# A change to a kernel

A Trainium2 kernel in Tile for eight cores. Each change is traced through the code before it is run; then its result is given, and at the end why.

## The inputs

From the reference program:

~~~python
kernel_name = 'mk_prb_d1_jaxref_r8_7c9216'
~~~

The reference program's inputs, by name, type and shape, before any split over the cores:

~~~text
L0_attn_x: bfloat16 [1, 2048, 256]
L0_attn_Wqkv: bfloat16 [768, 256]
L0_attn_Wout: bfloat16 [256, 256]
L0_ffn_gate_w: bfloat16 [32, 256]
L0_ffn_w11: bfloat16 [32, 128, 256]
L0_ffn_w33: bfloat16 [32, 128, 256]
L0_ffn_w22: bfloat16 [32, 256, 128]
L0_ffn_sw1: bfloat16 [256, 256]
L0_ffn_sw2: bfloat16 [256, 256]
L0_ffn_sw3: bfloat16 [256, 256]
~~~

## The kernel

This version passes the check below. Lines that stand in the diff are not repeated here, as marked.

~~~python
import ml_dtypes
import numpy as np
import concourse.bass as bass
from concourse import mybir
G8 = [list(range(8))]
BF = mybir.dt.bfloat16
F32 = mybir.dt.float32
ALU = mybir.AluOpType
ACTF = mybir.ActivationFunctionType
SH = ("core_a", "core_b", "hbm")
def input_shard_spec():
    return {
        "L0_attn_x": (None, SH, None),
        "L0_attn_Wout": (None, SH),
        "L0_ffn_w11": (SH, None, None),
        "L0_ffn_w33": (SH, None, None),
        "L0_ffn_w22": (SH, None, None),
        "L0_ffn_sw1": (SH, None),
        "L0_ffn_sw3": (SH, None),
        "L0_ffn_sw2": (None, SH),
    }
def _tables():
    inv = 1.0 / 10000.0 ** (np.arange(0, 16, 2, dtype=np.float32) / 16)
    pos = np.arange(2048, dtype=np.float32)
    ang = np.outer(pos, inv)
    ang = np.concatenate([ang, ang], axis=-1)
    cos, sin = np.cos(ang).T, np.sin(ang).T
    sin = sin * np.where(np.arange(16) % 2 == 0, -1.0, 1.0)[:, None]
    rope = np.stack([cos, sin], axis=1).reshape(16, 2, 8, 256).transpose(2, 0, 1, 3)
# ... lines 30 to 35 stand in the diff
    x, out = ins["L0_attn_x"], outs[0]
    small_np, rope_np = _tables()
    small_d = nc.inline_tensor(small_np, name="small_tab")
    rope_d = nc.inline_tensor(rope_np, name="rope_tab")
    cT_all = nc.dram_tensor("cT_all", [4, 2048], BF)
    m_d = nc.dram_tensor("m_d", [2, 16, 128], BF)
    from contextlib import ExitStack
    from itertools import count
    uid = count()
    ET = mybir.EngineType
    with ExitStack() as es:
        sb = es.enter_context(tc.sbuf_pool(name="sb", bufs=1))
        wk = es.enter_context(tc.sbuf_pool(name="wk", bufs=4))
        pp = es.enter_context(tc.sbuf_pool(name="pp", bufs=6))
        psS = es.enter_context(tc.psum_pool(name="psS", bufs=2))
        psA = es.enter_context(tc.psum_pool(name="psA", bufs=1))
        psG = es.enter_context(tc.psum_pool(name="psG", bufs=3))
        es.enter_context(tc.manual_schedule(engines={ET.PE, ET.Activation, ET.DVE, ET.Pool, ET.SP}))
        x_own = sb.tile([128, 2, 256], BF, name="x_own")
        ident_t = sb.tile([128, 128], BF, name="ident")
        ident = ident_t[:]
        wqk = sb.tile([128, 2, 2, 256], BF, name="wqk")
        wa = sb.tile([96, 256], BF, name="wa")
        wv = sb.tile([32, 256], BF, name="wv")
        wc = sb.tile([128, 2, 64], BF, name="wc")
        w11 = sb.tile([128, 4, 256], BF, name="w11")
        w33 = sb.tile([128, 4, 256], BF, name="w33")
        w22 = sb.tile([128, 4, 2, 128], BF, name="w22")
        rope = sb.tile([128, 2, 256], BF, name="rope")
        wqk_d = ins["L0_attn_Wqkv"].rearrange("(a s h d) c -> a s d h c", a=3, h=2, d=16)
        nc.sync.dma_start(out=x_own[:], in_=x[0].rearrange("(n p) d -> p n d", p=128))
        nc.scalar.dma_start(out=ident, in_=small_d[:, :])
        for a in (1, 0):
            for h in range(2):
                nc.sync.dma_start(out=wqk[:, a, h, :], in_=wqk_d[a, :, :, h, :])
        nc.scalar.dma_start(out=wa[64:96], in_=ins["L0_ffn_gate_w"][:, :])
        pid = nc.sync.partition_id()
        nc.sync.dma_start(out=rope[:], in_=rope_d[bass.ds(pid, 1)].rearrange("o p (a f) -> (o p) a f", a=2))
# ... lines 74 to 82 stand in the diff
        Wst = sb.tile([128, 256], BF, name="Wst")
        ones = sb.tile([128, 128], BF, name="ones")
        nc.vector.memset(ones[:], 1.0)
        Vaug = sb.tile([128, 16, 2, 17], BF, name="Vaug")
# ... lines 87 to 95 stand in the diff
            nc.vector.bn_stats(out=st[:, n, :], in_=x_own[:, n, :])
        for n in range(2):
            nc.vector.bn_aggr(out=mv[:, n, :], in_=st[:, n, :])
        veps = sb.tile([128, 2], F32, name="veps")
        nc.vector.tensor_scalar(veps[:], mv[:, :, 1], 1e-5, None, ALU.add)
        negm = sb.tile([128, 2], F32, name="negm")
# ... lines 102 to 110 stand in the diff
                xn[:, n, :], x_own[:, n, :], mv[:, n, 0:1], rstd[:, n : n + 1], ALU.subtract, ALU.mult
            )
        tpr = psA.tile([128, 2, 256], BF, name="tpr", tag="A")
        for k in range(2):
            for n in range(2):
                nc.tensor.transpose(tpr[:, k, n * 128 : n * 128 + 128], x_own[:, n, k * 128 : k * 128 + 128], ident)
        xT_own = sb.tile([128, 2, 256], BF, name="xT_own")
# ... lines 118 to 153 stand in the diff
            cp = wk.tile([128, 2, 256], BF, name="cp", tag="cp", bufs=2)
# ... lines 155 to 172 stand in the diff
        waT = sb.tile([128, 2, 96], BF, name="waT")
        nc.scalar.copy(waT[:], tpa[:])
        lg = psA.tile([128, 3, 32], F32, name="lg", tag="A")
        for n in range(2):
            for k in range(2):
                nc.tensor.matmul(lg[:, n, :], xT_own[:, k, n * 128 : n * 128 + 128], waT[:, k, 64:96], start=k == 0, stop=k == 1)
        for k in range(2):
            nc.tensor.matmul(lg[:, 2, :], ones[:], waT[:, k, 64:96], start=k == 0, stop=k == 1)
        gsum = sb.tile([128, 32], F32, name="gsum")
        nc.vector.tensor_copy(gsum[:], lg[:, 2, :])
        z = sb.tile([128, 2, 32], F32, name="z")
        for n in range(2):
            nc.vector.scalar_tensor_tensor(z[:, n, :], gsum[:], negm[:, n : n + 1], lg[:, n, :], ALU.mult, ALU.add)
        for n in range(2):
            nc.vector.tensor_scalar(z[:, n, :], z[:, n, :], rstd[:, n : n + 1], None, ALU.mult)
        sg = sb.tile([128, 2, 32], F32, name="sg")
        nc.scalar.activation(sg[:], z[:], ACTF.Tanh, scale=0.5)
        gm = sb.tile([128, 2, 8], F32, name="gm")
        nc.vector.tensor_reduce(gm[:], z[:].rearrange("p n (g e) -> p n g e", e=4), mybir.AxisListType.X, ALU.max)
        tpb = psG.tile([128, 2, 32], BF, name="tpb", tag="G")
        for k in range(2):
            nc.tensor.transpose(tpb[:, k, :], wv[:, k * 128 : k * 128 + 128], ident_t[0:32, 0:32])
        WvT = sb.tile([128, 2, 32], BF, name="WvT")
        nc.scalar.copy(WvT[:], tpb[:])
        m8 = sb.tile([128, 2, 8], F32, name="m8")
        pen = sb.tile([128, 2, 8], F32, name="pen")
        zm = sb.tile([128, 2, 32], F32, name="zm")
        m6 = sb.tile([128, 2, 8], F32, name="m6")
        wsel = sb.tile([128, 2, 32], F32, name="wsel")
        wsum = sb.tile([128, 2], F32, name="wsum")
        wrec = sb.tile([128, 2], F32, name="wrec")
        cw = sb.tile([128, 2, 32], BF, name="cw")
        for n in range(2):
            nc.vector.max(out=m8[:, n, :], in_=gm[:, n, :])
        for n in range(2):
            nc.vector.tensor_scalar(pen[:, n, :], gm[:, n, :], m8[:, n, 3:4], -1e30, ALU.is_lt, ALU.mult)
        nc.vector.tensor_tensor(
            zm[:].rearrange("p n (g e) -> p (n g) e", e=4),
            z[:].rearrange("p n (g e) -> p (n g) e", e=4),
            pen[:].rearrange("p n g -> p (n g)").unsqueeze(2).to_broadcast([128, 16, 4]),
            ALU.add,
        )
        for n in range(2):
            nc.vector.max(out=m6[:, n, :], in_=zm[:, n, :])
        nc.vector.tensor_scalar(sg[:], sg[:], 0.5, 0.5, ALU.mult, ALU.add)
        for n in range(2):
            nc.vector.scalar_tensor_tensor(
                wsel[:, n, :], zm[:, n, :], m6[:, n, 5:6], sg[:, n, :], ALU.is_ge, ALU.mult, accum_out=wsum[:, n : n + 1]
            )
        nc.vector.reciprocal(wrec[:], wsum[:])
        for n in range(2):
            nc.vector.tensor_scalar(cw[:, n, :], wsel[:, n, :], wrec[:, n : n + 1], 1.25, ALU.mult, ALU.mult)
        w11T = sb.tile([128, 4, 2, 128], BF, name="w11T")
        w33T = sb.tile([128, 4, 2, 128], BF, name="w33T")
        w22T = sb.tile([128, 4, 256], BF, name="w22T")
        for w, wt, eng in ((w11, w11T, nc.scalar.copy), (w33, w33T, nc.scalar.copy)):
            t8 = psS.tile([128, 4, 2, 128], BF, name="t8", tag="S")
            for e in range(4):
                for k in range(2):
# ... lines 232 to 254 stand in the diff
            for k in range(2):
                for j in range(4):
                    nc.tensor.matmul(ps[32 * j : 32 * j + 32, :], waT[:, k, c0 : c0 + 32], xch(j, k), start=k == 0, stop=k == 1)
        tpw = psG.tile([32, 256], BF, name="tpw", tag="G")
        for n in range(2):
# ... lines 260 to 275 stand in the diff
        nc.vector.tensor_tensor(hs[:], a1s[:], us[:], ALU.mult)
        for j in range(4):
            nc.sync.dma_start(out=stack[32:64, 512 * j : 512 * j + 512], in_=hs[32 * j : 32 * j + 32, :])
        H = sb.tile([128, 4, 2048], BF, name="H")
        def gu(m):
            j, e = m // 4, m % 4
            g = psG.tile([128, 512], F32, name="g", tag="G")
            u = psG.tile([128, 512], F32, name="u", tag="G")
            for k in range(2):
                nc.tensor.matmul(g[:], w11T[:, e, k, :], xch(j, k), start=k == 0, stop=k == 1)
            for k in range(2):
                nc.tensor.matmul(u[:], w33T[:, e, k, :], xch(j, k), start=k == 0, stop=k == 1)
            return m, g, u
        def tanh(un):
            m, g, u = un
            th = wk.tile([128, 512], BF, name="th", tag="th")
            nc.scalar.activation(th[:], g[:], ACTF.Tanh, scale=0.5)
            return m, g, u, th
        def gate(un):
            m, g, u, th = un
            a1 = wk.tile([128, 512], BF, name="a1", tag="a1")
            nc.vector.scalar_tensor_tensor(a1[:], th[:], 1.0, g[:], ALU.add, ALU.mult)
            a2 = wk.tile([128, 512], BF, name="a2", tag="a2")
            nc.vector.tensor_tensor(a2[:], a1[:], u[:], ALU.mult)
            return m, a2
        def hmul(un):
            m, a2 = un
            j, e = m // 4, m % 4
            sl = slice(512 * j, 512 * j + 512)
            nc.gpsimd.tensor_tensor(H[:, e, sl], a2[:], cbc[:, e, sl], ALU.mult)
        def qk(j, kts):
            tiles = []
            for s, kt in enumerate(kts):
                c0 = 128 * max(0, kt - 4 * j)
                S = psS.tile([128, 2, 512], F32, name="S", tag="S")
                tiles.append((kt, c0, S))
            for h in range(2):
                for s, (kt, c0, S) in enumerate(tiles):
                    b = s * 64 + h * 32
                    nc.tensor.matmul(
                        S[:, h, c0:512],
                        KR[b : b + 32, kt * 128 : kt * 128 + 128],
                        QR[b : b + 32, 512 * j + c0 : 512 * j + 512],
                        start=True,
# ... lines 320 to 331 stand in the diff
                        pattern=[[0, 2], [1, 128]],
                        compare_op=ALU.is_ge,
                        fill=0.0,
                        base=0,
                        channel_multiplier=-1,
                    )
                res.append((kt, P))
            return res
        def pv(j, ps, acc):
            for kt, P in ps:
                for qt in range(max(0, kt - 4 * j), 4):
                    for h in range(2):
                        nc.tensor.matmul(
                            acc[:, qt, h, 0:17],
                            P[:, h, qt * 128 : qt * 128 + 128],
                            Vaug[:, kt, h, :],
                            start=kt == 0 and qt == 0 and h == 0,
                            stop=kt == 4 * j + 3 and h == 1,
                            skip_group_check=True,
                        )
        good = sb.tile([128, 4, 4, 2], F32, name="good")
        def norm(j, acc, q0, q1):
            n = q1 - q0
            rec = wk.tile([128, n, 2], F32, name="rec", tag="rec", bufs=2)
            nc.vector.reciprocal(rec[:], acc[:, q0:q1, :, 16])
            on = wk.tile([128, n, 2, 16], BF, name="on", tag="on", bufs=2)
            nc.vector.tensor_tensor(
                on[:].rearrange("p a h d -> p (a h) d"),
                acc[:, q0:q1, :, 0:16].rearrange("p a h d -> p (a h) d"),
                rec[:].rearrange("p a h -> p (a h)").unsqueeze(2).to_broadcast([128, 2 * n, 16]),
                ALU.mult,
            )
            return on
        def check(j, acc, q0, q1):
            ge = wk.tile([128, q1 - q0, 2], F32, name="ge", tag="ge", bufs=2)
            nc.vector.tensor_scalar(ge[:], acc[:, q0:q1, :, 16], SUM_LO, None, ALU.is_ge)
            nc.vector.scalar_tensor_tensor(
                good[:, j, q0:q1], acc[:, q0:q1, :, 16], SUM_HI, ge[:], ALU.is_le, ALU.mult
            )
        def flip(j, on, q0, q1):
            tO = psG.tile([32, 512], BF, name="tO", tag="G")
            n = q1 - q0
            for qt in range(n):
                nc.tensor.transpose(tO[:, qt * 128 : qt * 128 + 128], on[:, qt].rearrange("p h d -> p (h d)"), ident)
            nc.vector.tensor_copy(stack[0:32, 512 * j + 128 * q0 : 512 * j + 128 * q1], tO[:, 0 : 128 * n])
        parts = {}
        def ymoe(t, y, first=True):
            for e in range(4):
                nc.tensor.matmul(
                    y, H[:, e, 128 * t : 128 * t + 128], w22T[:, e, :],
                    start=e == 0 and first, stop=False, skip_group_check=True,
                )
        def part_of(j):
            if j not in parts:
                parts[j] = sb.tile([128, 1024], BF, name=f"part{j}_{next(uid)}")
            return parts[j]
        def yend(t, n, y):
            j = t // 4
            for i in range(n):
                nc.tensor.matmul(
                    y[:, i, :], stack[:, 128 * (t + i) : 128 * (t + i) + 128], Wst[:],
                    start=False, stop=i == n - 1, skip_group_check=True,
                )
            return j, 256 * (t % 4)
        def yout(t, n, y):
            j, c = yend(t, n, y)
            nc.vector.scalar_tensor_tensor(
                part_of(j)[:, c : c + 256 * n],
                x_all[:, t // 2, t % 2 : t % 2 + n].rearrange("p n d -> p (n d)"),
                0.125,
                y[:, 0:n].rearrange("p n d -> p (n d)"),
                ALU.mult,
                ALU.add,
            )
        def ytile(t):
# ... lines 407 to 413 stand in the diff
            red = sb.tile([16, f], BF, name=f"red{j}_{t0}_{next(uid)}")
            fin = sb.tile([128, f], BF, name=f"fin{j}_{t0}_{next(uid)}")
            with tc.collective(replica_groups=G8, shared_outs=[red[:], fin[:]], shared_ins=[pslice], sems=2) as cc:
                inc = cc.remote_dma_broadcast_einops(
                    red[:], pslice, remote_sem=cc.sems[0], reduce="R (S q) f -> S q f", op=ALU.add
                )
                yield
                inc2 = cc.remote_dma_broadcast_einops(fin[:], red[:], remote_sem=cc.sems[1], repeat="R q f -> S (R q) f")
# ... lines 422 to 446 stand in the diff
        flips = []
        exs = []
        ylast = {}
        def ypre(t2):
            ylast[t2] = psG.tile([128, 2, 256], F32, name="yl", tag="G")
            for n in range(2):
                t = 12 + 2 * t2 + n
                nc.tensor.matmul(
                    ylast[t2][:, n, :], ident8[:], x_all[:, t // 2, t % 2, :],
                    start=n == 0, stop=False, skip_group_check=True,
                )
                ymoe(t, ylast[t2][:, n, :], first=False)
        def drain(q):
            while q:
                for _ in q.pop(0):
# ... lines 462 to 467 stand in the diff
            if prev is not None:
                pj, pps, pkt = prev
                if pkt == 1:
                    acc = psA.tile([128, 4, 2, 32], F32, name="acc", tag="A")
                pv(pj, pps, acc)
                if pkt == 4 * pj + 3:
                    done = (pj, 0, 4)
                elif pkt == 13:
                    done = (3, 0, 2)
            ps = expo(j, tiles)
            if un is not None:
                hmul(gate(un))
                un = None
            if done is not None:
                dj, q0, q1 = done
                on = norm(dj, acc, q0, q1)
                check(dj, acc, q0, q1)
                flips.append((gi if dj == 3 else gi + 1, dj, on, q0, q1))
            if flips and flips[0][0] <= gi:
                _, fj, fo, q0, q1 = flips.pop(0)
                flip(fj, fo, q0, q1)
            for t in Y_AT.get(gi, []):
                ytile(t)
                if t % 4 == 3:
                    exs.append(exchange(t // 4))
            if gi == 1:
                with tc.collective(replica_groups=G8, shared_outs=[x_all[:]], sems=1) as cc:
                    inc = cc.remote_dma_broadcast_einops(
                        x_all[:], x_own[:], remote_sem=cc.sems[0], repeat="R p n d -> S p R n d"
                    )
# ... lines 498 to 513 stand in the diff
        nc.vector.tensor_reduce(gmin[:], good[:].rearrange("p a b c -> p (a b c)"), mybir.AxisListType.X, ALU.min)
        flip(3, on, 2, 4)
        gtp = psG.tile([1, 128], BF, name="gtp", tag="G")
        nc.tensor.transpose(gtp[:], gmin[:], ident)
        yend(14, 2, ylast[1])
# ... lines 519 to 552 stand in the diff
        nc.vector.tensor_scalar(flag[:], gm1[:], 0.5, None, ALU.is_lt)
        unsafe = nc.values_load(flag[0:1, 0:1], min_val=0, max_val=1)
        with tc.If(unsafe > 0):
            mneg = sb.tile([128, 128], F32, name="mneg")
            nc.gpsimd.memset(mneg[:], 0.0)
            nc.gpsimd.affine_select(
                mneg[:], mneg[:], pattern=[[-1, 128]], compare_op=ALU.is_ge, fill=-1e30, base=0, channel_multiplier=1
            )
            mall = sb.tile([128, 16, 2, 4], F32, name="mall")
            mrow = sb.tile([128, 2, 16], BF, name="mrow")
            nc.vector.memset(mall[:], -3e38)
            for i in range(16):
                for c in range(i // 4 + 1):
                    w = min(512, 128 * (i + 1) - 512 * c)
                    S = psS.tile([128, 2, 512], F32, name="S", tag="S")
                    for h in range(2):
                        nc.tensor.matmul(
                            S[:, h, 0:w],
                            QR[32 * h : 32 * h + 16, 128 * i : 128 * i + 128],
                            KR[32 * h : 32 * h + 16, 512 * c : 512 * c + w],
                            start=True,
                            stop=True,
                        )
                    if c == i // 4:
                        nc.vector.tensor_tensor(
                            S[:, :, w - 128 : w],
                            S[:, :, w - 128 : w],
                            mneg[:].unsqueeze(1).to_broadcast([128, 2, 128]),
                            ALU.add,
                        )
                    nc.vector.tensor_reduce(mall[:, i, :, c], S[:, :, 0:w], mybir.AxisListType.X, ALU.max)
            nc.vector.tensor_reduce(
                mrow[:].rearrange("p h i -> p i h"), mall[:], mybir.AxisListType.X, ALU.max
            )
            nc.vector.tensor_scalar(mrow[:], mrow[:], -1.0, None, ALU.mult)
            mT = psG.tile([16, 2, 128], BF, name="mT", tag="G")
            for h in range(2):
                nc.tensor.transpose(mT[:, h, :], mrow[:, h, :], ident)
            mTs = sb.tile([16, 2, 128], BF, name="mTs")
            nc.vector.tensor_copy(mTs[:], mT[:])
            nc.sync.dma_start(out=m_d[:, :, :].rearrange("h i q -> i h q"), in_=mTs[:])
            for s in range(2):
                for h in range(2):
                    b = 64 * s + 32 * h + 16
                    nc.sync.dma_start(out=QR[b : b + 1, :], in_=m_d[h : h + 1].rearrange("o i q -> o (i q)"))
            parts.clear()
            for j in range(4):
                acc = psA.tile([128, 4, 2, 32], F32, name="acc", tag="A")
                for i in range(2 * j + 2):
                    kts = [2 * i, 2 * i + 1]
                    pv(j, expo(j, qk(j, kts)), acc)
# ... lines 604 to 608 stand in the diff
~~~

## The check

Each version is built for the chip and then run in the instruction-level simulator with its race detector on. The run must end, and the outputs must be finite and agree with the reference within bounds. A version can fail by a data race, a semaphore race, a deadlock, NaN or inf, wrong values, a read of memory that it has not written, or a refusal by the build. The simulator fills memory that was never written with NaN and refuses most reads of bytes that still belong to an earlier tile. Tile gives a tile its slot at its first write; tiles of one tag take their slots in the order in which the code first writes them, while other ready work may be reordered; a deadlock over slots is found when the kernel is built.

## Change 1, to the kernel above

~~~diff
--- before.py
+++ after.py
@@ -30,6 +30,7 @@
     rope = np.tile(rope.reshape(8, 1, 16, 512), (1, 8, 1, 1)).reshape(8, 128, 512)
     b = ml_dtypes.bfloat16
     return np.eye(128, dtype=np.float32).astype(b), rope.astype(b)
+ONE_PAIR = float(np.frombuffer(b"\x80\x3f\x80\x3f", dtype=np.float32)[0])
 SUM_LO, SUM_HI = 1e-28, 1e30
 def kernel(tc, ins, outs):
     nc = tc.nc
@@ -74,9 +75,6 @@
         nc.sync.dma_start(out=wv[:], in_=ins["L0_attn_Wqkv"][bass.ds(pid * 32 + 512, 32), :])
         nc.sync.dma_start(out=wa[0:32], in_=ins["L0_ffn_sw1"][:, :])
         nc.sync.dma_start(out=wa[32:64], in_=ins["L0_ffn_sw3"][:, :])
-        nc.sync.dma_start(out=w22[:], in_=ins["L0_ffn_w22"].rearrange("e (p two) i -> p e two i", two=2))
-        nc.sync.dma_start(out=wc[:, :, 0:32], in_=ins["L0_attn_Wout"].rearrange("(k p) e -> p k e", p=128))
-        nc.sync.dma_start(out=wc[:, :, 32:64], in_=ins["L0_ffn_sw2"].rearrange("(k p) e -> p k e", p=128))
         mhalf = sb.tile([128, 2], F32, name="mhalf")
         nc.gpsimd.memset(mhalf[:], -0.5)
         stack = sb.tile([128, 2048], BF, name="stack")
@@ -87,9 +85,11 @@
         nc.vector.memset(Vaug[:, :, :, 16:17], 1.0)
         KR = sb.tile([128, 2048], BF, name="KR")
         QR = sb.tile([128, 2048], BF, name="QR")
-        nc.vector.memset(KR[:], 1.0)
+        nc.vector.memset(KR[:].bitcast(F32), ONE_PAIR)
         nc.gpsimd.dma_start(out=w11[:], in_=ins["L0_ffn_w11"].rearrange("e i d -> i e d"))
         nc.gpsimd.dma_start(out=w33[:], in_=ins["L0_ffn_w33"].rearrange("e i d -> i e d"))
+        nc.gpsimd.dma_start(out=w22[:], in_=ins["L0_ffn_w22"].rearrange("e (p two) i -> p e two i", two=2))
+        nc.gpsimd.memset(QR[:].bitcast(F32), 0.0)
         st = sb.tile([128, 2, nc.vector.BN_STATS_DIM], F32, name="st")
         mv = sb.tile([128, 2, 2], F32, name="mv")
         for n in range(2):
@@ -102,9 +102,9 @@
         nc.vector.tensor_scalar(negm[:], mv[:, :, 0], -1.0, None, ALU.mult)
         ident8 = sb.tile([128, 128], BF, name="ident8")
         nc.vector.tensor_scalar(ident8[:], ident, 0.125, None, ALU.mult)
+        sel = sb.tile([128, 16], BF, name="sel")
         rstd = sb.tile([128, 2], F32, name="rstd")
         nc.gpsimd.tensor_tensor(rstd[:], veps[:], mhalf[:], ALU.pow)
-        nc.gpsimd.memset(QR[:], 0.0)
         xn = sb.tile([128, 2, 256], BF, name="xn")
         for n in range(2):
             nc.vector.tensor_scalar(
@@ -118,36 +118,45 @@
         nc.scalar.copy(xT_own[:], tpr[:])
         WT = sb.tile([128, 2, 2, 2, 128], BF, name="WT")
         WS = sb.tile([128, 2, 2, 2, 128], BF, name="WS")
-        for a in (1, 0):
-            tq = psS.tile([128, 2, 2, 128], BF, name="tq", tag="S")
-            for h in range(2):
-                for k in range(2):
-                    nc.tensor.transpose(tq[:, k, h, :], wqk[:, a, h, k * 128 : k * 128 + 128], ident)
-            nc.scalar.copy(WT[:, a], tq[:])
-            sw = WS[:, a].rearrange("p k h (i two) -> p (k h i) two", two=2)
-            sr = tq[:].rearrange("p k h (i two) -> p (k h i) two", two=2)
+        xnT_own = sb.tile([128, 2, 2, 128], BF, name="xnT_own")
+        xnT = sb.tile([128, 2, 8, 2, 128], BF, name="xnT")
+        x_all = sb.tile([128, 8, 2, 256], BF, name="x_all")
+        def wq_half(a, tq, h):
+            for k in range(2):
+                nc.tensor.transpose(tq[:, k, h, :], wqk[:, a, h, k * 128 : k * 128 + 128], ident)
+        def swapped(a, eng):
+            sw, sr = (W[:, a].rearrange("p k h (i two) -> p (k h i) two", two=2) for W in (WS, WT))
             for r in range(2):
-                nc.scalar.copy(sw[:, :, r], sr[:, :, 1 - r])
-        tp = psG.tile([128, 2, 256], BF, name="tpx", tag="G")
-        for k in range(2):
-            for n in range(2):
-                nc.tensor.transpose(tp[:, k, n * 128 : n * 128 + 128], xn[:, n, k * 128 : k * 128 + 128], ident)
-        xnT_own = sb.tile([128, 2, 256], BF, name="xnT_own")
-        nc.vector.tensor_copy(xnT_own[:], tp[:])
-        xnT = sb.tile([128, 8, 2, 256], BF, name="xnT")
-        x_all = sb.tile([128, 8, 2, 256], BF, name="x_all")
-        with tc.collective(replica_groups=G8, shared_outs=[xnT[:]], sems=1) as cc:
-            inc = cc.remote_dma_broadcast_einops(xnT[:], xnT_own[:], remote_sem=cc.sems[0], repeat="R p k t -> S p R k t")
-            cc.wait_inc(cc.sems[0], inc, acquire=[xnT[:]])
+                eng(sw[:, :, r], sr[:, :, 1 - r])
+        def xn_half(n):
+            tp = psG.tile([128, 2, 128], BF, name="tpx", tag="G")
+            for k in range(2):
+                nc.tensor.transpose(tp[:, k, :], xn[:, n, k * 128 : k * 128 + 128], ident)
+            nc.vector.tensor_copy(xnT_own[:, n], tp[:])
+        tq1 = psS.tile([128, 2, 2, 128], BF, name="tq", tag="S")
+        wq_half(1, tq1, 0)
+        xn_half(0)
+        wq_half(1, tq1, 1)
+        xn_half(1)
+        nc.scalar.copy(WT[:, 1], tq1[:])
+        tq0 = psS.tile([128, 2, 2, 128], BF, name="tq", tag="S")
+        wq_half(0, tq0, 0)
+        wq_half(0, tq0, 1)
+        nc.scalar.copy(WT[:, 0], tq0[:])
+        swapped(1, nc.vector.tensor_copy)
+        swapped(0, nc.vector.tensor_copy)
         Kown = sb.tile([128, 2, 256], BF, name="Kown")
         Qown = sb.tile([128, 2, 256], BF, name="Qown")
         for a, dst in ((1, Kown), (0, Qown)):
-            pa = [psS.tile([128, 2, 256], F32, name=f"pa{r}", tag="S") for r in range(2)]
+            if a:
+                pa = [psS.tile([128, 2, 256], F32, name=f"pa{r}", tag="S") for r in range(2)]
+            else:
+                pa = [psG.tile([128, 2, 256], F32, name=f"pb{r}", tag="G") for r in range(2)]
             for r, W in ((0, WT), (1, WS)):
                 for h in range(2):
                     for k in range(2):
                         nc.tensor.matmul(
-                            pa[r][:, h, :], W[:, a, k, h, :], xnT_own[:, k, :], start=k == 0, stop=k == 1
+                            pa[r][:, h, :], W[:, a, k, h, :], xnT_own[:, :, k, :], start=k == 0, stop=k == 1
                         )
             t1 = wk.tile([128, 2, 256], BF, name="t1", tag="rt", bufs=2)
             t2 = wk.tile([128, 2, 256], BF, name="t2", tag="rt2", bufs=2)
@@ -155,18 +164,34 @@
             cb, sb_ = (rope[:, i, :].unsqueeze(1).to_broadcast([128, 2, 256]) for i in range(2))
             nc.scalar.copy(cp[:], pa[0][:])
             nc.vector.tensor_tensor(t1[:], cp[:], cb, ALU.mult)
-            nc.vector.tensor_tensor(t2[:], pa[1][:], sb_, ALU.mult)
+            if a:
+                nc.vector.tensor_tensor(t2[:], pa[1][:], sb_, ALU.mult)
+            else:
+                cp2 = wk.tile([128, 2, 256], BF, name="cp2")
+                nc.scalar.copy(cp2[:], pa[1][:])
+                nc.vector.tensor_tensor(t2[:], cp2[:], sb_, ALU.mult)
             nc.vector.tensor_tensor(dst[:], t1[:], t2[:], ALU.add)
-        with tc.collective(replica_groups=G8, shared_outs=[KR[:], QR[:]], sems=1) as cc:
-            inc = 0
-            for own, dst in ((Kown, KR), (Qown, QR)):
+        with tc.collective(replica_groups=G8, shared_outs=[xnT[:], KR[:], QR[:]], sems=4) as cc:
+            incs = [
+                cc.remote_dma_broadcast_einops(
+                    xnT[:, n], xnT_own[:, n], remote_sem=cc.sems[n], repeat="R p k t -> S p R k t"
+                )
+                for n in range(2)
+            ]
+            for n in range(2):
+                cc.wait_inc(cc.sems[n], incs[n], acquire=[xnT[:, n]])
+            incs = []
+            for i, (own, dst) in enumerate(((Kown, KR), (Qown, QR))):
+                inc = 0
                 for h in range(2):
                     for s in range(2):
                         b = 64 * s + 32 * h
                         inc += cc.remote_dma_broadcast_einops(
-                            dst[b : b + 16, :], own[:, h, :], remote_sem=cc.sems[0], rearrange="R (S d) t -> S d (R t)"
+                            dst[b : b + 16, :], own[:, h, :], remote_sem=cc.sems[2 + i], rearrange="R (S d) t -> S d (R t)"
                         )
-            cc.wait_inc(cc.sems[0], inc, acquire=[KR[:], QR[:]])
+                incs.append(inc)
+            cc.wait_inc(cc.sems[2], incs[0], acquire=[KR[:]])
+            cc.wait_inc(cc.sems[3], incs[1], acquire=[QR[:]])
         tpa = psG.tile([128, 2, 96], BF, name="tpa", tag="G")
         for k in range(2):
             nc.tensor.transpose(tpa[:, k, :], wa[:, k * 128 : k * 128 + 128], ident_t[0:96, 0:96])
@@ -232,23 +257,25 @@
                     nc.tensor.transpose(t8[:, e, k, :], w[:, e, k * 128 : k * 128 + 128], ident)
             eng(wt[:], t8[:])
         def xch(j, k):
-            return xnT[:, 2 * j : 2 * j + 2, k, :]
+            return xnT[:, :, 2 * j : 2 * j + 2, k, :].rearrange("p n r t -> p r n t")
         cbc = sb.tile([128, 4, 2048], BF, name="cbc")
         def load_cbc(j):
             nc.sync.dma_start(
                 out=cbc[:, :, 512 * j : 512 * j + 512],
                 in_=cT_all[:, 512 * j : 512 * j + 512].unsqueeze(0).to_broadcast([128, 4, 512]),
             )
-        vps = psA.tile([128, 16, 32], F32, name="vps", tag="A")
-        for kt in range(16):
-            for k in range(2):
-                nc.tensor.matmul(
-                    vps[:, kt, :],
-                    xnT[:, kt // 2, k, (kt % 2) * 128 : (kt % 2) * 128 + 128],
-                    WvT[:, k, :],
-                    start=k == 0,
-                    stop=k == 1,
-                )
+        t8 = psS.tile([128, 4, 2, 128], BF, name="t8", tag="S")
+        for e in range(4):
+            for k in range(2):
+                nc.tensor.transpose(t8[:, e, k, :], w22[:, e, k, :], ident)
+        nc.scalar.copy(w22T[:].rearrange("p e (d k) -> p e k d", k=2), t8[:])
+        vps = psG.tile([128, 16, 32], F32, name="vps", tag="G")
+        for n in range(2):
+            for r in range(8):
+                for k in range(2):
+                    nc.tensor.matmul(
+                        vps[:, 2 * r + n, :], xnT[:, n, r, k, :], WvT[:, k, :], start=k == 0, stop=k == 1
+                    )
         gs = psG.tile([128, 512], F32, name="gs", tag="G")
         us = psG.tile([128, 512], F32, name="us", tag="G")
         for ps, c0 in ((gs, 0), (us, 32)):
@@ -260,16 +287,23 @@
             nc.tensor.transpose(tpw[:, n * 128 : n * 128 + 128], cw[:, n, :], ident)
         cT_own = sb.tile([32, 256], BF, name="cT_own")
         nc.vector.tensor_copy(cT_own[:], tpw[:])
+        nc.vector.tensor_copy(Vaug[:, :, :, 0:16], vps[:].rearrange("p t (h d) -> p t h d", h=2))
         with tc.collective(replica_groups=G8, shared_outs=[cT_all[:, :]], sems=1) as cc:
             inc = cc.remote_dma_broadcast_einops(cT_all[:, :], cT_own[:], remote_sem=cc.sems[0], rearrange="R (S e) t -> S e (R t)")
             cc.wait_inc(cc.sems[0], inc, acquire=[cT_all[:, :]])
-        for j in range(4):
+        load_cbc(0)
+        nc.sync.dma_start(out=wc[:, :, 0:32], in_=ins["L0_attn_Wout"].rearrange("(k p) e -> p k e", p=128))
+        nc.sync.dma_start(out=wc[:, :, 32:64], in_=ins["L0_ffn_sw2"].rearrange("(k p) e -> p k e", p=128))
+        for j in range(1, 4):
             load_cbc(j)
         nc.gpsimd.memset(stack[64:128], 0.0)
         nc.gpsimd.memset(Wst[64:128], 0.0)
+        with nc.allow_low_precision("ones and zeros"):
+            nc.vector.tensor_reduce(
+                sel[:], ident.rearrange("p (r q) -> p q r", r=8), mybir.AxisListType.X, ALU.add
+            )
         ths = wk.tile([128, 512], BF, name="ths", tag="th")
         nc.scalar.activation(ths[:], gs[:], ACTF.Tanh, scale=0.5)
-        nc.vector.tensor_copy(Vaug[:, :, :, 0:16], vps[:].rearrange("p t (h d) -> p t h d", h=2))
         a1s = wk.tile([128, 512], BF, name="a1s", tag="a1")
         nc.vector.scalar_tensor_tensor(a1s[:], ths[:], 1.0, gs[:], ALU.add, ALU.mult)
         hs = sb.tile([128, 512], BF, name="hs")
@@ -320,12 +354,23 @@
                         stop=True,
                     )
             return tiles
+        tri = sb.tile([128, 128], BF, name="tri")
+        nc.gpsimd.affine_select(
+            tri[:], ones[:], pattern=[[1, 128]], compare_op=ALU.is_ge, fill=0.0, base=0, channel_multiplier=-1
+        )
         def expo(j, tiles):
             res = []
             for kt, c0, S in tiles:
                 P = pp.tile([128, 2, 512], BF, name="P", tag="P")
                 nc.scalar.activation(P[:, :, c0:512], S[:, :, c0:512], ACTF.Exp, scale=0.25)
-                if kt >= 4 * j:
+                if kt == 15:
+                    nc.vector.tensor_tensor(
+                        P[:, :, c0 : c0 + 128],
+                        P[:, :, c0 : c0 + 128],
+                        tri[:].unsqueeze(1).to_broadcast([128, 2, 128]),
+                        ALU.mult,
+                    )
+                elif kt >= 4 * j:
                     nc.gpsimd.affine_select(
                         P[:, :, c0 : c0 + 128],
                         P[:, :, c0 : c0 + 128],
@@ -407,7 +452,7 @@
             y = psG.tile([128, 1, 256], F32, name="y", tag="G")
             ymoe(t, y[:, 0, :])
             yout(t, 1, y)
-        def exchange(j, t0=0, n=4):
+        def exchange(j, t0=0, n=4, last=None):
             part = parts[j]
             f = 256 * n
             pslice = part[:, 256 * t0 : 256 * t0 + f]
@@ -422,25 +467,26 @@
                 yield
                 cc.wait_inc(cc.sems[0], inc, acquire_for_writing=[pslice])
                 cc.wait_inc(cc.sems[1], inc2, acquire=[fin[:]])
+            if last is not None:
+                for i in range(2):
+                    nc.vector.tensor_copy(last[i][:], fin[:, 512 * i : 512 * i + 512])
+                return
             r0 = 512 * j + 128 * t0
             nc.sync.dma_start(
                 out=out[0, r0 : r0 + 128 * n, :].rearrange("(t p) d -> p t d", p=128),
                 in_=fin[:].rearrange("p (t d) -> p t d", t=n),
             )
         un = None
-        t8 = psG.tile([128, 4, 2, 128], BF, name="t8", tag="G")
-        for e in range(4):
-            for k in range(2):
-                nc.tensor.transpose(t8[:, e, k, :], w22[:, e, k, :], ident)
-        nc.scalar.copy(w22T[:].rearrange("p e (d k) -> p e k d", k=2), t8[:])
-        tpc = psG.tile([64, 256], BF, name="tpc", tag="G")
-        for k in range(2):
-            nc.tensor.transpose(tpc[:, k * 128 : k * 128 + 128], wc[:, k, :], ident)
-        nc.scalar.copy(Wst[0:32], tpc[0:32])
-        nc.scalar.mul(Wst[32:64], tpc[32:64], 0.5)
+        def wout():
+            tpc = psG.tile([64, 256], BF, name="tpc", tag="G")
+            for k in range(2):
+                nc.tensor.transpose(tpc[:, k * 128 : k * 128 + 128], wc[:, k, :], ident)
+            nc.scalar.copy(Wst[0:32], tpc[0:32])
+            nc.scalar.mul(Wst[32:64], tpc[32:64], 0.5)
         groups = [(j, [2 * i, 2 * i + 1]) for j in range(4) for i in range(2 * j + 2)]
         Y_AT = {gi: [gi - 6] for gi in range(6, 18)}
         PRE_AT = {17: 0, 18: 1}
+        GU_AT = {gi: gi + 1 for gi in range(8)} | {gi: gi for gi in range(9, 16)}
         hm = None
         prev = None
         acc = None
@@ -462,6 +508,7 @@
                     pass
         def flat(ap):
             return ap.rearrange("p n d -> p (n d)")
+        un = tanh(gu(0))
         for gi, (j, kts) in enumerate(groups):
             tiles = qk(j, kts)
             done = None
@@ -498,16 +545,29 @@
                     cc.wait_inc(cc.sems[0], inc, acquire=[x_all[:]])
             if gi in PRE_AT:
                 ypre(PRE_AT[gi])
-            if gi < 16:
-                un = tanh(gu(gi))
+            if gi == 4:
+                wout()
+            if gi in GU_AT:
+                un = tanh(gu(GU_AT[gi]))
             while exs and next(exs[0], 0) == 0:
                 exs.pop(0)
             prev = (j, ps, kts[-1])
         drain(exs)
         part3 = part_of(3)
+        gall = sb.tile([1, 8, 16], BF, name="gall")
+        a2a = [sb.tile([128, 512], BF, name=f"a2a{i}") for i in range(2)]
+        red = [sb.tile([16, 512], BF, name=f"red3{i}") for i in range(2)]
+        fin = [sb.tile([128, 512], BF, name=f"fin3{i}") for i in range(2)]
+        half = [part3[:, 512 * i : 512 * i + 512] for i in range(2)]
+        A2A, GATH = "R (S q) f -> S (R q) f", "R q f -> S (R q) f"
+        def fold(i):
+            for c, eng in ((0, nc.scalar.copy), (1, nc.vector.tensor_copy)):
+                ps = psG.tile([16, 256], F32, name="fold", tag="G")
+                nc.tensor.matmul(ps[:], sel[:], a2a[i][:, 256 * c : 256 * c + 256], start=True, stop=True)
+                eng(red[i][:, 256 * c : 256 * c + 256], ps[:])
         pv(3, prev[1], acc)
         yend(12, 2, ylast[0])
-        nc.scalar.copy(part3[:, 0:512], flat(ylast[0]))
+        nc.scalar.copy(half[0], flat(ylast[0]))
         on = norm(3, acc, 2, 4)
         check(3, acc, 2, 4)
         gmin = sb.tile([128, 1], BF, name="gmin")
@@ -519,34 +579,22 @@
         gl = sb.tile([1, 16], BF, name="gl")
         nc.vector.tensor_reduce(gl[:, 0:1], gtp[:], mybir.AxisListType.X, ALU.min)
         nc.vector.tensor_copy(gl[:, 1:16], gl[:, 0:1].to_broadcast([1, 15]))
-        nc.scalar.copy(part3[:, 512:768], ylast[1][:, 0, :])
-        nc.vector.tensor_copy(part3[:, 768:1024], ylast[1][:, 1, :])
-        gall = sb.tile([1, 8, 16], BF, name="gall")
-        red = [sb.tile([16, 512], BF, name=f"red3{i}") for i in range(2)]
-        fin = [sb.tile([128, 512], BF, name=f"fin3{i}") for i in range(2)]
-        half = [part3[:, 512 * i : 512 * i + 512] for i in range(2)]
-        SCAT, GATH = "R (S q) f -> S q f", "R q f -> S (R q) f"
-        with tc.collective(replica_groups=G8, shared_outs=[gall[:]], sems=1) as cc:
-            inc = cc.remote_dma_broadcast_einops(gall[:], gl[:], remote_sem=cc.sems[0], repeat="R p f -> S p R f")
-            cc.wait_inc(cc.sems[0], inc, acquire=[gall[:]])
-        with tc.collective(replica_groups=G8, shared_outs=[red[0][:]], shared_ins=[half[0]], sems=1) as cc:
-            inc = cc.remote_dma_broadcast_einops(red[0][:], half[0], remote_sem=cc.sems[0], reduce=SCAT, op=ALU.add)
-            cc.wait_inc(cc.sems[0], inc, acquire=[red[0][:]], acquire_for_writing=[half[0]])
+        nc.scalar.copy(half[1], flat(ylast[1]))
         with tc.collective(
-            replica_groups=G8, shared_outs=[red[1][:], fin[0][:], fin[1][:]], shared_ins=[half[1]], sems=3
+            replica_groups=G8, shared_outs=[a2a[0][:], a2a[1][:], fin[0][:], fin[1][:], gall[:]], sems=5
         ) as cc:
-            i0 = cc.remote_dma_broadcast_einops(red[1][:], half[1], remote_sem=cc.sems[0], reduce=SCAT, op=ALU.add)
-            i1 = cc.remote_dma_broadcast_einops(fin[0][:], red[0][:], remote_sem=cc.sems[1], repeat=GATH)
-            cc.wait_inc(cc.sems[0], i0, acquire=[red[1][:]], acquire_for_writing=[half[1]])
-            i2 = cc.remote_dma_broadcast_einops(fin[1][:], red[1][:], remote_sem=cc.sems[2], repeat=GATH)
-            cc.wait_inc(cc.sems[1], i1, acquire=[fin[0][:]])
-            cc.wait_inc(cc.sems[2], i2, acquire=[fin[1][:]])
-        for i in range(2):
-            r0 = 1536 + 256 * i
-            nc.sync.dma_start(
-                out=out[0, r0 : r0 + 256, :].rearrange("(t p) d -> p t d", p=128),
-                in_=fin[i][:].rearrange("p (t d) -> p t d", t=2),
-            )
+            ia = cc.remote_dma_broadcast_einops(a2a[0][:], half[0], remote_sem=cc.sems[0], rearrange=A2A)
+            ig = cc.remote_dma_broadcast_einops(gall[:], gl[:], remote_sem=cc.sems[4], repeat="R p f -> S p R f")
+            cc.wait_inc(cc.sems[0], ia, acquire=[a2a[0][:]])
+            fold(0)
+            ib = cc.remote_dma_broadcast_einops(a2a[1][:], half[1], remote_sem=cc.sems[1], rearrange=A2A)
+            i0 = cc.remote_dma_broadcast_einops(fin[0][:], red[0][:], remote_sem=cc.sems[2], repeat=GATH)
+            cc.wait_inc(cc.sems[4], ig, acquire=[gall[:]])
+            cc.wait_inc(cc.sems[1], ib, acquire=[a2a[1][:]])
+            fold(1)
+            i1 = cc.remote_dma_broadcast_einops(fin[1][:], red[1][:], remote_sem=cc.sems[3], repeat=GATH)
+            cc.wait_inc(cc.sems[2], i0, acquire=[fin[0][:]])
+            cc.wait_inc(cc.sems[3], i1, acquire=[fin[1][:]])
         gm1 = sb.tile([1, 1], F32, name="gm1")
         nc.vector.tensor_reduce(gm1[:], gall[:].rearrange("p r f -> p (r f)"), mybir.AxisListType.X, ALU.min)
         flag = sb.tile([1, 1], mybir.dt.int32, name="flag")
@@ -604,5 +652,11 @@
                 flip(j, norm(j, acc, 0, 4), 0, 4)
                 for t in range(4):
                     ytile(4 * j + t)
-                for _ in exchange(j):
+                for _ in exchange(j, last=fin if j == 3 else None):
                     pass
+        for i in range(2):
+            r0 = 1536 + 256 * i
+            nc.sync.dma_start(
+                out=out[0, r0 : r0 + 256, :].rearrange("(t p) d -> p t d", p=128),
+                in_=fin[i][:].rearrange("p (t d) -> p t d", t=2),
+            )
~~~

### Trace

**Step 1. Hunks in order.**
- `ONE_PAIR` is a float whose bits are two bf16 ones.
- Three sync loads are removed (`w22`, two halves of `wc`).
- `KR` and `QR` memsets go through `bitcast(F32)`; `w22` loads on gpsimd.
- `sel` [128,16] BF is declared.
- Weight transposes are split by half. `xnT_own` becomes [128,2,2,128] and `xnT` [128,2,8,2,128]. `WS` is filled from `WT` on DVE. The Q projection uses `pb0`, `pb1` in psG tag "G", and `cp2` is new in wk.
- One collective with four semaphores carries `xnT`, `KR`, `QR`.
- `xch` gets a new index order. The `w22` transposes move to psS tag "S". `vps` moves from psA "A" to psG "G".
- The `Vaug` copy moves up to just after the `cT_own` copy. `wc` loads follow `load_cbc(0)`. `sel` is written.
- `tri` masks kt == 15.
- `exchange` gets `last`; `wout()` runs at gi 4; `GU_AT` shifts the gate units by one.
- The tail replaces reduce-scatter by an all-to-all plus `fold` in PSUM, with five semaphores. The last output DMA follows the `If`.

**Step 2. Bitcast memsets.** Bytes 80 3f 80 3f are the bf16 value 1.0 twice, finite as fp32. 2048 bf16 become 1024 words per partition, all of `KR`. Zero in `QR` is the same bytes at either width. The remote rows are 16 of each 32 and fall on top afterwards. Nothing is left unwritten.

**Step 3. Projection.** PE order: `tq1` half 0, `tpx`, `tq1` half 1, `tpx`, then `tq0`. psS has two slots, so `tq1` and `tq0` fit; `pa0` and `pa1` follow their release by the ACT copies `WT[:, 1]` and `WT[:, 0]`, which need nothing later. `swapped` reads `WT`, not `tq`, so it holds no bank. `WS[.., r]` takes `WT[.., 1-r]`, the same pair swap as removed. For a = 0, `pb0` and `pb1` use "G" after two `tpx` tiles: first trip slots 0 and 1 for `tpx`, then `pb0` slot 2, and `pb1` a released `tpx` slot. The `tpx` reader is the copy into `xnT_own[:, n]`, earlier on DVE than anything waiting on `pb`. No circular wait there. The rhs `xnT_own[:, :, k, :]` is 2 x 128 = 256 columns, matching `pa[r][:, h, :]`.

**Step 4. First collective.** `sems[0]` and `sems[1]` each count one half of `xnT`; `sems[2]` counts four `KR` broadcasts, `sems[3]` four `QR` broadcasts. Each has one wait for its own sum, so no wait can be met by another stream's increments. Source `xnT_own[:, n]` is [p,k,t] and the target slice is [p,R,k,t], as the einops string says.

**Step 5. Index change.** `xch(j,k)` takes [p, n, r=2j..2j+1, t] and turns it to r n t. Token 512j + 256r' + 128n + t sits in that order, the order of the old chunk. `vps[:, 2*r+n, :]` equals old kt = 2r + n. Values agree.

**Step 6. Slots of tag "G" around `vps`.** psG is opened with `bufs=3`. In code order the first writes are:
1. `vps = psG.tile([128, 16, 32], F32, name="vps", tag="G")`, 16 x 32 x 4 = 2048 bytes, one bank;
2. `gs = psG.tile(...)`;
3. `us = psG.tile(...)`;
4. `tpw = psG.tile([32, 256], BF, name="tpw", tag="G")`.

Could psG have room for four? psS holds [128,2,512] F32, two banks each, two buffers, so 4; psA 1; psG 3. That is 8, all the banks that the Trainium skill gives PSUM. Three slots it is.

Before the change `vps` lay in psA, so `gs`, `us`, `tpw` filled the three slots exactly. Now `tpw` needs one of `vps`, `gs`, `us` to be released first. Their readers:
- `vps`: `nc.vector.tensor_copy(Vaug[:, :, :, 0:16], vps[:]...)`.
- `gs`: `nc.scalar.activation(ths[:], gs[:], ...)` and, on DVE, the `a1s` instruction.
- `us`: the `hs` multiply on DVE, `a1s[:], us[:]`.

Where do these stand on DVE? The new order is

`nc.vector.tensor_copy(cT_own[:], tpw[:])`
`nc.vector.tensor_copy(Vaug[:, :, :, 0:16], vps[:]...)`
then the `sel` reduce, `a1s`, `hs`.

So every release that `tpw` could use comes after the `cT_own` copy on DVE, and that copy reads `tpw`.

**Step 7. Can the order be changed?** The kernel enters `tc.manual_schedule(engines={ET.PE, ET.Activation, ET.DVE, ET.Pool, ET.SP})`, which names DVE and PE. By its name it keeps the written order on those engines; the Trainium skill does not describe it, but does state that the VectorE queue is strict FIFO. If the order is as written:
- PE: `tpw` transpose waits for the release of `vps`;
- the release waits for the `Vaug` copy;
- the `Vaug` copy sits behind the `cT_own` copy on DVE;
- the `cT_own` copy waits for the `tpw` transpose.

That is a cycle of four. If ready DVE work could still be hoisted, the `Vaug` copy, whose input is complete, would go first and the cycle would not close. The explicit list of all five engines speaks against that freedom. Moving the copy above its old place, but one line below the `cT_own` copy, does not help. Whether lines 87 to 95 or others touch `Vaug` does not matter, since its writer here waits on nothing else.

**Step 8. Remaining "G" and "S" use.** The third `t8` in psS waits for the copy of the first, on ACT, earlier in order. `gu(0)` before the loop takes `g` and `u` after `tpw`, `gs`, `us`, all read earlier in DVE order. At gi 4, `wout` comes after `hmul(gate(un))`, so `g` and `u` are free. In the tail, `yl0`, `yl1` and `tO`, `gtp` rotate, and `fold` comes after both `flat(ylast[i])` copies. These close.

**Step 9. Gate units and tail.** `GU_AT` gives 1..8 for gi 0..7, nothing at 8, then 9..15; with `gu(0)` all 16 units run once. `ytile(0)` at gi 6 needs units 0..3, already multiplied; `ytile(4)` at gi 10 needs up to 7, done by then. `wout` at gi 4 precedes `ytile(0)`. `sel[p, q]` is 1 when p mod 16 = q, so `sel.T @ a2a` sums the eight cores' rows into [16,256] F32, 1 KiB of a bank. The lhsT and rhs are both SBUF bf16. Five semaphores, one wait each. The fallback writes `fin` after `sems[2]` and `sems[3]` are met, and the output DMA reads it after. `tri` is written by gpsimd from `ones`, set early.

**Step 10. Weighing.** The single finding is step 6: four live "G" tiles in three slots, with the only releases behind the instruction that waits. It depends on no data and no timing once DVE order is fixed, and a slot deadlock is found at build, before any value is computed. The open point is how strictly `manual_schedule` holds DVE's order. Nothing else suspected stayed open. The forecast is a deadlock at `tpw`.

Verdict before the run: it deadlocks (chance of passing: 17 in 100).

### Result

The version deadlocked.

~~~text
concourse.bass_interp.DeadlockException: Deadlock detected!
Tile tpw_395 (needed by I-396, InstMatmult from kernel.py::287) is waiting for a slot of tag 'G' of pool 'psG' (bufs=3); all of that tag's slots are held by gs_377, us_378, vps_344.
If the tiles on a line above must be live at the same time, raise bufs= for their tag or give some of them another tag.
Core 0, ins I-397, InstMatmult from kernel.py::287 deadlocked waiting for instruction I-396, InstMatmult from kernel.py::287 to start in instruction I-397
Core 0, ins I-399, InstTensorCopy from kernel.py::289 deadlocked waiting for instruction I-396, InstMatmult from kernel.py::287 to complete in instruction I-399
Core 0, ins I-399, InstTensorCopy from kernel.py::289 deadlocked waiting for instruction I-397, InstMatmult from kernel.py::287 to complete in instruction I-399
Core 0, ins I-400, InstTensorCopy from kernel.py::290 deadlocked waiting for instruction I-399, InstTensorCopy from kernel.py::289 to start in instruction I-400
Core 0, ins I-403, InstRemoteDMABroadcastHostgenTriggerAnt from kernel.py::292 deadlocked waiting for instruction I-399, InstTensorCopy from kernel.py::289 to complete in instruction I-403
Core 0, ins I-404, InstRemoteWaitInc from kernel.py::293 deadlocked waiting for instruction I-403, InstRemoteDMABroadcastHostgenTriggerAnt from kernel.py::292 to complete in instruction I-404
Core 0, ins I-405, InstDMACopy from kernel.py::263 deadlocked waiting for instruction I-403, InstRemoteDMABroadcastHostgenTriggerAnt from kernel.py::292 to complete in instruction I-405
Core 0, ins I-405, InstDMACopy from kernel.py::263 deadlocked waiting for instruction I-404, InstRemoteWaitInc from kernel.py::293 to complete in instruction I-405
Core 0, ins I-406, InstDMACopy from kernel.py::295 deadlocked waiting for instruction I-405, InstDMACopy from kernel.py::263 to start in instruction I-406
Core 0, ins I-407, InstDMACopy from kernels/tile_
~~~

## Trying a fix

Step 6 of the trace, with step 7's cycle, found this fault: `tpw_395`, needed by I-396, waits while `gs_377`, `us_378` and `vps_344` hold all three slots. I-399 (`cT_own`) waits for the transposes, and I-400 (`Vaug`) behind it is the release of `vps`. That copy must precede `tpw`.

~~~diff
--- before.py
+++ after.py
@@ -283,4 +283,5 @@
                 for j in range(4):
                     nc.tensor.matmul(ps[32 * j : 32 * j + 32, :], waT[:, k, c0 : c0 + 32], xch(j, k), start=k == 0, stop=k == 1)
+        nc.vector.tensor_copy(Vaug[:, :, :, 0:16], vps[:].rearrange("p t (h d) -> p t h d", h=2))
         tpw = psG.tile([32, 256], BF, name="tpw", tag="G")
         for n in range(2):
@@ -288,5 +289,4 @@
         cT_own = sb.tile([32, 256], BF, name="cT_own")
         nc.vector.tensor_copy(cT_own[:], tpw[:])
-        nc.vector.tensor_copy(Vaug[:, :, :, 0:16], vps[:].rearrange("p t (h d) -> p t h d", h=2))
         with tc.collective(replica_groups=G8, shared_outs=[cT_all[:, :]], sems=1) as cc:
             inc = cc.remote_dma_broadcast_einops(cT_all[:, :], cT_own[:], remote_sem=cc.sems[0], rearrange="R (S e) t -> S e (R t)")
~~~

The `Vaug` copy needs only the `vps` matmuls, which precede `gs`, `us` and `tpw` on PE, so it runs and frees a slot for `tpw`; `cT_own` can then follow. No tile or bank is added, and `g` and `u` later reuse slots whose readers come earlier. The remaining risk is a fault that the build's deadlock hid, in the merged collective, the new tail or the fallback's write of `fin`; none shows in the printed code. Chance of passing: 80 in 100.

The patched version passed the check.

The run confirms that with the `Vaug` copy first, `tpw` gets a slot of "G" and the rest passes the check, though the patched version was not run on a chip. The patch cures the fault for the check and keeps the whole change. It gives up a little order freedom: the `cT_own` copy, and the send that reads it, now stand behind the `Vaug` copy on VectorE. Merely swapping the two copies, untested, would give the same VectorE order: the `Vaug` copy has to run before `tpw` is first written, but it need not be written above `tpw` in the code.

## Why change 1 failed

The deciding rule is that a tag's slot frees only after its tile's last use, here its last reader, and the last reader of each holder is on VectorE, as is the reader of the tile that waits. With the VectorE order held, one of those last readers has to stand before the `cT_own` copy, and none did. The slots come from `bufs=3` and the order from the code and the message. Before the change `vps` sat in `psA`, so `gs`, `us` and `tpw` exactly filled the three slots.

On a chip. The build stops while the instructions are being ordered, so no program exists and nothing reaches a chip.

The trace in hindsight. Step 6 decided it: four tiles of tag "G", three slots, and every release written after the `cT_own` copy. Step 7 left open how strictly `manual_schedule` holds the DVE order, and rested on its name; I-400 waiting for I-399 to start settles that for this pair. The bank sum in step 6, 4 + 1 + 3 = 8, holds. The build stopped at `tpw` and gave no values, so the failing run does not settle what steps 2, 4, 5 and 9 closed, nor the values of step 3 and the slots of step 8 after `tpw`; the patched version differs only in where the `Vaug` copy stands, so the check accepts them there on the paths that its run takes.

To carry over. When a change moves a tile into another tag, count the live tiles of that tag against `bufs` at each first write from there on. Where they exceed it, check that some holder can be released without waiting for the tile that needs the slot: a last reader on the same in-order engine as that tile's reader has to stand before it, and one on another engine must not depend on that tile, directly or through its queue.
